# A change to a kernel

A Trainium2 kernel in Tile for eight cores. Each change is traced through the code before it is run; then its result is given, and at the end why.

## The inputs

From the reference program:

~~~python
kernel_name = 'mk_decoder_preln_d1_seqx_r4_11f102'
~~~

The reference program's inputs, by name, type and shape, before any split over the cores:

~~~text
x: bfloat16 [32, 256, 256]
ctx_1024: bfloat16 [32, 256, 256]
L0_attn_ln1_w: bfloat16 [256]
L0_attn_ln1_b: bfloat16 [256]
L0_attn_ln2_w: bfloat16 [256]
L0_attn_ln2_b: bfloat16 [256]
L0_attn_att_tmk: bfloat16 [1, 1, 256]
L0_attn_att_tmv: bfloat16 [1, 1, 256]
L0_attn_att_tmr: bfloat16 [1, 1, 256]
L0_attn_time_decay: bfloat16 [256]
L0_attn_time_first: bfloat16 [256]
L0_attn_Wk: bfloat16 [256, 256]
L0_attn_Wv: bfloat16 [256, 256]
L0_attn_Wr: bfloat16 [256, 256]
L0_attn_Wo: bfloat16 [256, 256]
L0_attn_ffn_tmk: bfloat16 [1, 1, 256]
L0_attn_ffn_tmr: bfloat16 [1, 1, 256]
L0_attn_Wkey: bfloat16 [1024, 256]
L0_attn_Wrec: bfloat16 [256, 256]
L0_attn_Wval: bfloat16 [256, 1024]
L0_ffn_U1: bfloat16 [256, 64]
L0_ffn_V1: bfloat16 [64, 1024]
L0_ffn_b1: bfloat16 [1024]
L0_ffn_U2: bfloat16 [1024, 64]
L0_ffn_V2: bfloat16 [64, 256]
L0_ffn_b2: bfloat16 [256]
~~~

## The kernel

This version passes the check below.

~~~python
import random
import numpy as np
import concourse.bass as bass
from concourse import mybir
from concourse.masks import make_identity
F = mybir.ActivationFunctionType
A = mybir.AluOpType
X = mybir.AxisListType.X
BF = mybir.dt.bfloat16
FP = mybir.dt.float32
EPS = 1e-5
P = 128
NS = 4
T = 256
BIAS = {1: 0, 2: 0, 3: 0, 4: 0}
C = 256
CORES = ("core_a", "core_b", "hbm")
def input_shard_spec():
    return {"x": (CORES, None, None), "ctx_1024": (CORES, None, None)}
def _tables():
    p = np.arange(P)
    r = p // 16
    mask = np.zeros((1, 512), np.float32)
    mp = np.zeros((P, 7, 256), np.float32)
    for L in range(1, 8):
        mask[0, (8 + L) * 8:(8 + L) * 8 + L] = -1e18
        mask[0, 128 + L * 8:128 + L * 8 + 8 - L] = -1e18
        for c in range(P):
            mp[c, L - 1, 128 + c if c // 16 >= L else (8 - L) * 16 + c] = 1.0
    mask[0, 256:448] = mask[0, 0:192]
    e8 = np.zeros((P, 8), np.float32)
    e8[p, r] = 1.0
    return mask, mp.reshape(P, -1), e8
class Ap:
    def __init__(self, tile, steps, stand):
        self.tile, self.steps, self.stand = tile, steps, stand
    def _step(self, f, stand):
        return Ap(self.tile, self.steps + [f], stand)
    def __getitem__(self, k):
        try:
            st = self.stand[k]
        except IndexError:
            st = self.stand
        return self._step(lambda a: a[k], st)
    def rearrange(self, p, **kw):
        return self._step(lambda a: a.rearrange(p, **kw), self.stand.reshape(self.stand.shape[0], -1))
    def unsqueeze(self, d):
        return self._step(lambda a: a.unsqueeze(d), self.stand)
    def to_broadcast(self, sh):
        return self._step(lambda a: a.to_broadcast(sh), np.broadcast_to(np.int8(0), sh))
    @property
    def n(self):
        return max(1, self.stand.size // self.stand.shape[0]) if self.stand.ndim else 1
    def real(self):
        a = self.tile.real()
        for f in self.steps:
            a = f(a)
        return a
class Tl:
    def __init__(self, pool, shape, dt, kw, psum):
        self.pool, self.shape, self.dt, self.kw, self.psum = pool, shape, dt, kw, psum
        self.tag = (id(pool), kw.get("tag", kw["name"]))
        self.bufs = kw.get("bufs", pool.bufs)
        self._r = None
        self.left = 0
        self.free_at = 0.0
    def __getitem__(self, k):
        return Ap(self, [lambda a: a[k]], np.broadcast_to(np.int8(0), self.shape)[k])
    def real(self):
        if self._r is None:
            self._r = self.pool.pool.tile(self.shape, self.dt, **self.kw)
        return self._r
class Pl:
    def __init__(self, pool, bufs, psum=False):
        self.pool, self.bufs, self.psum = pool, bufs, psum
    def tile(self, shape, dt, **kw):
        return Tl(self, shape, dt, kw, self.psum)
class Op:
    pass
class Planner:
    HOP = 190
    def __init__(self):
        self.ops, self.last_w, self.readers, self.group = [], {}, {}, 0
    def add(self, eng, fn, outs, ins, dur, lat=0, table=None, dma=False):
        o = Op()
        o.eng, o.fn, o.dur, o.lat, o.table, o.group = eng, fn, dur, lat, table, self.group
        o.tiles, o.deps, o.succ = [], set(), []
        o.dma = dma
        for t in ins:
            o.deps.update(self.last_w.get(t, ()))
        for t in outs:
            rd, ws = self.readers.get(t, ()), self.last_w.get(t, [])
            o.deps.update(rd)
            if not (dma and t not in ins):
                o.deps.update(ws)
            else:
                o.deps.update(w for w in ws if not w.dma)
        o.deps.discard(o)
        for t in outs:
            self.last_w[t] = self.last_w.get(t, []) + [o] if dma else [o]
            self.readers[t] = []
        for t in ins:
            self.readers.setdefault(t, []).append(o)
        for t in set(outs) | set(ins):
            if isinstance(t, Tl):
                o.tiles.append(t)
                t.left += 1
        o.i = len(self.ops)
        self.ops.append(o)
        return o
    def plan(self, bias):
        ops = self.ops
        for o in ops:
            for d in o.deps:
                d.succ.append(o)
        for o in reversed(ops):
            o.cp = o.dur + o.lat + max((q.cp + (0 if q.eng == o.eng else self.HOP) for q in o.succ), default=0)
        rnd = random.Random(bias.get("seed", 0))
        amp = bias.get("amp", 0)
        for o in ops:
            o.prio = o.cp + bias.get(o.group, 0) + rnd.uniform(0, amp)
        prio = lambda o: o.prio
        queues = {}
        for o in ops:
            for t in o.tiles:
                q = queues.setdefault(t.tag, [])
                if t not in q:
                    q.append(t)
        where = {t: (q, k) for q in queues.values() for k, t in enumerate(q)}
        for o in ops:
            o.need = len(o.deps)
            o.ready = 0.0
        cand = {}
        free, table, order = {}, [None], []
        for o in ops:
            if o.need == 0:
                cand.setdefault(o.eng, []).append(o)
        def slot_time(o):
            t0 = 0.0
            for t in o.tiles:
                q, k = where[t]
                if k >= t.bufs:
                    p = q[k - t.bufs]
                    for z in q[:k - t.bufs + 1]:
                        if z.left:
                            return None
                    t0 = max(t0, p.free_at)
            return t0
        n = 0
        while n < len(ops):
            best = None
            for e, cs in cand.items():
                f = free.get(e, 0.0)
                rs = []
                for o in cs:
                    st = slot_time(o)
                    if st is not None:
                        rs.append((max(o.ready, st), o))
                if not rs:
                    continue
                t = max(f, min(r for r, _ in rs))
                if best is None or t < best[0]:
                    best = (t, e, rs)
            assert best is not None, "no instruction can go"
            t, e, rs = best
            pick, pk = None, None
            for r, o in rs:
                if r <= t + 30:
                    sw = o.table is not None and o.table != table[0]
                    key = (prio(o) - (2500 if sw else 0), -o.i)
                    if pk is None or key > pk:
                        pick, pk, pr = o, key, max(r, t)
            o = pick
            d = o.dur
            if o.table is not None and o.table != table[0]:
                d += 1283
                table[0] = o.table
            o.start, end = pr, pr + d
            free[e] = end
            cand[e].remove(o)
            for tl in o.tiles:
                tl.left -= 1
                tl.free_at = max(tl.free_at, end + o.lat + self.HOP)
            for q in o.succ:
                q.need -= 1
                q.ready = max(q.ready, end + o.lat + (0 if q.eng == e else self.HOP))
                if q.need == 0:
                    cand.setdefault(q.eng, []).append(q)
            order.append(o)
            n += 1
        self.span = max(free.values())
        return order
def _real(a):
    return a.real() if isinstance(a, Ap) else a
class Rec:
    def __init__(self, plan, name, eng, dma=None):
        self.plan, self.name, self.eng = plan, name, eng
    def __getattr__(self, op):
        def call(*a, **kw):
            f = getattr(self.eng, op)
            aps = [v for v in list(a) + list(kw.values()) if isinstance(v, Ap)]
            out = kw["out"] if "out" in kw else a[0]
            ins = [v for v in aps if v is not out]
            acc = op == "matmul" and not kw.get("start")
            outs = [out.tile] if isinstance(out, Ap) else []
            dur, lat, table = self.cost(op, out, ins, a, kw)
            self.plan.add(self.name, lambda: f(*[_real(v) for v in a], **{k: _real(v) for k, v in kw.items()}),
                          outs, [v.tile for v in ins if not (op == "dma_start" and v.tile in outs)] + (outs if acc else []), dur, lat, table,
                          op == "dma_start")
        return call
    def cost(self, op, out, ins, a, kw):
        n = out.n if isinstance(out, Ap) else 256
        psum = any(v.tile.psum for v in ins)
        wide = any(v.tile.dt == FP and v.n > 8 for v in ins + ([out] if isinstance(out, Ap) else []))
        ptr = sum(v.n == 1 for v in ins)
        big = max([v.n for v in ins], default=n)
        if op == "dma_start":
            size = n * 256
            return (560, 1700 + size // 300, None) if self.name == "G" else (400, 1600 + size // 300, None)
        if self.name == "PE":
            return (10 if n <= 8 else 20 + 0.55 * n), 0, None
        if self.name == "S":
            f = [v for v in a if isinstance(v, F)][0]
            tab = {F.Exp: 0, F.Gelu_apprx_tanh: 11}.get(f)
            return (51 if psum else 93) + 0.833 * n + 93 * ptr, 0, tab
        if self.name == "G":
            if op == "memset":
                return 60, 0, None
            if any(v is A.pow for v in a):
                return 320 + 165 * n, 0, None
            return ((70 + 2.25 * n if op == "tensor_tensor" else 4.6 * n) if n > 8 else 165), 0, None
        if op == "tensor_tensor_scan":
            return 60 + 2.05 * n, 0, None
        if op == "reciprocal":
            return 50 + 6.3 * n, 0, None
        if op in ("bn_aggr", "memset"):
            return 75, 0, None
        if op in ("bn_stats", "tensor_reduce", "scalar_tensor_tensor"):
            return 66 + 1.04 * max(big, n), 0, None
        if op in ("tensor_scalar", "tensor_copy"):
            per = (0.52 if not wide else 1.04) if psum else (0.26 if not wide else 0.52)
            return 66 + per * n + 55 * ptr, 0, None
        return 66 + (1.04 if wide or psum else 0.525) * n, 0, None
def kernel(tc, ins, outs):
    nc = tc.nc
    plan = Planner()
    SD = Rec(plan, "S", nc.scalar)
    V, G, S, PE, D = (Rec(plan, n, e) for n, e in (("V", nc.vector), ("G", nc.gpsimd), ("S", nc.scalar), ("PE", nc.tensor), ("D", nc.sync)))
    lp = nc.allow_low_precision(reason="bf16 activations, fp32 accumulation")
    lp.__enter__()
    I = {k.replace("L0_attn_", "a_").replace("L0_ffn_", "f_"): v for k, v in ins.items()}
    x, ctx = I["x"], I["ctx_1024"]
    out = outs[0]
    from contextlib import ExitStack
    es = ExitStack()
    with es:
        cp = Pl(es.enter_context(tc.sbuf_pool(name="const", bufs=1)), 1)
        wk = Pl(es.enter_context(tc.sbuf_pool(name="work", bufs=2)), 2)
        pmm = Pl(es.enter_context(tc.psum_pool(name="pmm", bufs=1)), 1, True)
        turn = [0]
        def prep_tag(n=4):
            turn[0] = (turn[0] + 1) % n
            return ("res2", "res3", "wk2", "wk3")[turn[0]]
        drp = es.enter_context(tc.tile_pool(name="dr", bufs=2, space=bass.MemoryType.DRAM))
        dr = Pl(drp, 2)
        ident = cp.pool.tile([P, P], BF, name="ident")
        make_identity(nc, ident[:])
        wn = {}
        def load_w(nm):
            R, K = I[nm].shape
            if R * K > 65536:
                t = wk.tile([P, R // P, K], BF, name="n_" + nm, tag="pwb")
            else:
                t = wk.tile([P, R // P, K], BF, name="n_" + nm, tag=f"hh{len(wn) % 4}")
            D.dma_start(out=t[:], in_=I[nm].rearrange("(o p) k -> p o k", p=P))
            wn[nm] = t
        xts = []
        def load_x(s):
            xt = cp.tile([P, 2, C], BF, name=f"xt{s}")
            D.dma_start(out=xt[:], in_=x[s].rearrange("(i p) c -> p i c", p=P))
            xts.append(xt)
        rows = cp.tile([32, P], BF, name="rows")
        vec = {}
        nrow = 0
        load_x(0)
        for nm in ("a_Wk", "a_Wv", "a_Wr"):
            load_w(nm)
        for k, nm in enumerate(("a_ln1_w", "a_ln1_b", "a_ln2_w", "a_ln2_b", "a_att_tmk", "a_att_tmv", "a_att_tmr",
                                "a_ffn_tmk", "a_ffn_tmr", "a_time_decay", "a_time_first", "f_b1")):
            ap = I[nm]
            if len(ap.shape) == 3:
                ap = ap[0, 0]
            n = ap.shape[0] // P
            (SD if k % 2 else G).dma_start(out=rows[nrow:nrow + n, :], in_=ap.rearrange("(h p) -> h p", p=P))
            vec[nm] = (nrow, n)
            nrow += n
        for s in range(1, NS):
            load_x(s)
        load_w("a_Wo")
        cts = wk.tile([P, NS * 2, C], BF, name="cts", tag="pwa")
        for s in range(NS):
            SD.dma_start(out=cts[:, 2 * s:2 * s + 2, :], in_=ctx[s].rearrange("(i p) c -> p i c", p=P))
        for nm in ("a_Wkey", "a_Wrec", "a_Wval"):
            load_w(nm)
        mask_d, mp_d, e8_d = (nc.inline_tensor(t, name=f"tbl{k}") for k, t in enumerate(_tables()))
        maskt = cp.tile([1, 512], BF, name="maskt")
        G.dma_start(maskt[:], mask_d[:])
        e8 = cp.tile([P, 8], BF, name="e8")
        G.dma_start(e8[:], e8_d[:])
        mpt = cp.tile([P, 7, 256], BF, name="mpt")
        G.dma_start(mpt[:], mp_d[:].rearrange("p (a b) -> p a b", a=7))
        u1 = cp.tile([P, 2, 64], BF, name="u1")
        D.dma_start(out=u1[:], in_=I["f_U1"].rearrange("(o p) k -> p o k", p=P))
        v1 = cp.tile([64, 1024], BF, name="v1")
        D.dma_start(out=v1[:], in_=I["f_V1"][:, :])
        u2 = cp.tile([P, 8, 64], BF, name="u2")
        D.dma_start(out=u2[:], in_=I["f_U2"].rearrange("(o p) k -> p o k", p=P))
        v2 = cp.tile([65, C], BF, name="v2")
        D.dma_start(out=v2[0:64, :], in_=I["f_V2"][:, :])
        D.dma_start(out=v2[64:65, :], in_=I["f_b2"].rearrange("(o p) -> o p", o=1))
        ones = cp.tile([1, P], BF, name="ones")
        V.memset(ones[:], 1.0)
        neghalf = cp.tile([P, 4], FP, name="neghalf")
        V.memset(neghalf[:], -0.5)
        pv = pmm.tile([P, 32], BF, name="pv", tag=prep_tag())
        PE.transpose(pv[:, :nrow], rows[:nrow, :], ident[:nrow, :nrow])
        vecs = cp.tile([P, 32], FP, name="vecs")
        V.tensor_copy(vecs[:, :nrow], pv[:, :nrow])
        def vc(nm, h):
            a, n = vec[nm]
            return vecs[:, a + h:a + h + 1]
        om = cp.tile([P, 5, 2], FP, name="om")
        a0 = vec["a_att_tmk"][0]
        V.tensor_scalar(om[:].rearrange("p a b -> p (a b)"), vecs[:, a0:a0 + 10], -1.0, 1.0, A.mult, A.add)
        wdec = cp.tile([P, 2], FP, name="wdec")
        a0 = vec["a_time_decay"][0]
        S.activation(wdec[:], vecs[:, a0:a0 + 2], F.Exp)
        V.tensor_scalar(wdec[:], wdec[:], -1.0, None, A.mult)
        uh = cp.tile([P, 2], FP, name="uh")
        a0 = vec["a_time_first"][0]
        V.tensor_scalar(uh[:], vecs[:, a0:a0 + 2], 0.5, None, A.mult)
        mw = cp.tile([P, 4, 2], FP, name="mw")
        a0, aw, ab_ = (vec[k][0] for k in ("a_ffn_tmk", "a_ln2_w", "a_ln2_b"))
        for k, m in ((0, vecs[:, a0:a0 + 2]), (2, om[:, 3, :])):
            V.tensor_tensor(mw[:, k, :], m, vecs[:, aw:aw + 2], A.mult)
            V.tensor_tensor(mw[:, k + 1, :], m, vecs[:, ab_:ab_ + 2], A.mult)
        def wtrans(nm, c, k):
            t = wn[nm]
            R = t.shape[1]
            for o0 in range(0, R, 4):
                n = min(4, R - o0)
                ps = pmm.tile([P, 512], BF, name="wtp", tag=prep_tag(k))
                for o in range(n):
                    PE.transpose(ps[:, o * P:(o + 1) * P], t[:, o0 + o, c * P:(c + 1) * P], ident[:])
                yield o0 * P, ps, n * P
        W = {}
        def wpair(nm, mixi, mixname, k):
            R = wn[nm].shape[1] * P
            wa = cp.tile([P, 2, R], BF, name="wa_" + nm)
            wb = cp.tile([P, 2, R], BF, name="wb_" + nm)
            W[nm] = (wa, wb)
            for c in range(2):
                for c0, ps, n in wtrans(nm, c, k):
                    V.tensor_scalar(wa[:, c, c0:c0 + n], ps[:, :n], vc(mixname, c), None, A.mult)
                    S.activation(wb[:, c, c0:c0 + n], ps[:, :n], F.Copy, scale=om[:, mixi, c:c + 1])
        def wsingle(nm, K, scale, k):
            wa = cp.tile([P, K // P, wn[nm].shape[1] * P], BF, name="wt_" + nm)
            W[nm] = wa
            for c in range(K // P):
                for c0, ps, n in wtrans(nm, c, k):
                    if c % 4:
                        S.activation(wa[:, c, c0:c0 + n], ps[:, :n], F.Copy, scale=scale)
                    else:
                        V.tensor_scalar(wa[:, c, c0:c0 + n], ps[:, :n], scale, None, A.mult)
        cts2 = [cp.tile([P, 16, 2 * T], BF, name=f"ct{k}") for k in range(2)]
        def cprep(k):
            ct = cts2[k]
            for s in range(2):
                for h in range(2):
                    ps = pmm.tile([P, 512], BF, name="ctp", tag=prep_tag())
                    for i in range(2):
                        PE.transpose(ps[:, i * P:(i + 1) * P], cts[:, 4 * k + 2 * s + i, h * P:(h + 1) * P], ident[:])
                    S.activation(ct[:, 8 - h, s * T:(s + 1) * T], ps[:, :T], F.Copy)
            for j in range(1, 8):
                D.dma_start(out=ct[0:P - 16 * j, j - 1, :], in_=ct[16 * j:P, 8, :])
                D.dma_start(out=ct[P - 16 * j:P, j - 1, :], in_=ct[0:16 * j, 7, :])
            for L in range(1, 8):
                D.dma_start(out=ct[0:16 * L, 8 + L, :], in_=ct[0:16 * L, 8, :])
                D.dma_start(out=ct[16 * L:P, 8 + L, :], in_=ct[0:P - 16 * L, 8, :])
        wpair("a_Wk", 0, "a_att_tmk", 4)
        wpair("a_Wv", 1, "a_att_tmv", 4)
        wpair("a_Wr", 2, "a_att_tmr", 4)
        cprep(0)
        cprep(1)
        wsingle("a_Wo", 256, 0.5, 2)
        wpair("a_Wrec", 4, "a_ffn_tmr", 2)
        wsingle("a_Wkey", 256, 1.0, 2)
        wsingle("a_Wval", 1024, 0.5, 2)
        def stats(src, nm):
            st = wk.tile([P, 2, 6], FP, name="st_" + nm)
            mv = wk.tile([P, 2, 2], FP, name="mv_" + nm)
            for i in range(2):
                V.bn_stats(st[:, i, :], src[:, i, :])
            for i in range(2):
                V.bn_aggr(mv[:, i, :], st[:, i, :])
            return mv
        def normed(src, mv, nm):
            rs = wk.tile([P, 2, 2], FP, name="rs_" + nm)
            mr = wk.tile([P, 2], FP, name="mr_" + nm)
            G.tensor_scalar(rs[:, 0, :], mv[:, :, 1], EPS, None, A.add)
            G.tensor_scalar(mr[:], mv[:, :, 0], -1.0, None, A.mult)
            G.tensor_tensor(rs[:, 0, :], rs[:, 0, :], neghalf[:, :2], A.pow)
            G.tensor_tensor(rs[:, 1, :], mr[:], rs[:, 0, :], A.mult)
            n = wk.tile([P, 2, C], BF, name="n_" + nm)
            for i in range(2):
                S.activation(n[:, i, :], src[:, i, :], F.Identity, bias=rs[:, 1, i:i + 1], scale=rs[:, 0, i:i + 1])
            return n
        def feat_major(n, nm, s):
            ps = pmm.tile([P, 2, T], BF, name="tp_" + nm, tag=f"wk{s}")
            for h in range(2):
                for i in range(2):
                    PE.transpose(ps[:, h, i * P:(i + 1) * P], n[:, i, h * P:(h + 1) * P], ident[:])
            return ps
        def chain(s):
            plan.group = s + 1
            xt = xts[s]
            mv = stats(xt, "1")
            rs = wk.tile([P, 2, 2], FP, name="rs1")
            V.tensor_scalar(rs[:, 0, :], mv[:, :, 1], EPS, None, A.add)
            V.tensor_scalar(rs[:, 1, :], mv[:, :, 1], 1.0 + EPS, EPS * EPS, A.mult, A.add)
            G.tensor_tensor(rs[:].rearrange("p a b -> p (a b)"), rs[:].rearrange("p a b -> p (a b)"), neghalf[:, :4], A.pow)
            nmr = wk.tile([P, 2], FP, name="nmr")
            V.scalar_tensor_tensor(nmr[:], mv[:, :, 0], -1.0, rs[:, 0, :], A.mult, A.mult)
            n0 = wk.tile([P, 2, C], BF, name="n0")
            n1 = wk.tile([P, 2, C], BF, name="n1")
            for i in range(2):
                V.tensor_scalar(n1[:, i, :], xt[:, i, :], mv[:, i, 0:1], rs[:, 1, i:i + 1], A.subtract, A.mult)
            ps = feat_major(n1, "1", s)
            h1 = wk.tile([P, 2, T + 2], BF, name="h1")
            for h in range(2):
                G.memset(h1[:, h, 0:2], 0.0)
                S.activation(h1[:, h, 2:], ps[:, h, :], F.Identity, bias=vc("a_ln1_b", h), scale=vc("a_ln1_w", h))
            def mixmm(ps, wab, hb, m0, N=P):
                for c in range(2):
                    PE.matmul(ps, lhsT=wab[0][:, c, m0:m0 + N], rhs=hb[:, c, 2:], start=c == 0, stop=False)
                    PE.matmul(ps, lhsT=wab[1][:, c, m0:m0 + N], rhs=hb[:, c, 1:T + 1], start=False, stop=c == 1)
            pk = pmm.tile([P, 2, T], FP, name="pk", tag=f"wk{s}")
            for m in range(2):
                mixmm(pk[:, m, :], W["a_Wk"], h1, m * P)
            ks = wk.tile([P, 2, T], FP, name="ks")
            S.activation(ks[:], pk[:], F.Copy)
            pvv = pmm.tile([P, 2, T], FP, name="pvv", tag=f"res{s}" if s < 2 else f"wk{s}")
            for m in range(2):
                mixmm(pvv[:, m, :], W["a_Wv"], h1, m * P)
            vs = wk.tile([P, 2, T], BF, name="vs")
            S.activation(vs[:], pvv[:], F.Copy)
            pr = pmm.tile([P, 2, T], FP, name="pr", tag=f"wk{s}")
            for m in range(2):
                mixmm(pr[:, m, :], W["a_Wr"], h1, m * P)
            thr = wk.tile([P, 2, T], BF, name="thr")
            S.activation(thr[:], pr[:], F.Tanh, scale=0.5)
            pp = wk.tile([P, 2, T + 1], FP, name="pp")
            G.memset(pp[:, :, 0:1], -1e38)
            for h in range(2):
                V.tensor_tensor_scan(pp[:, h, 1:], wdec[:, h:h + 1].to_broadcast([P, T]), ks[:, h, :], -1e38, A.add, A.max)
            z1 = wk.tile([P, 2, T], BF, name="z1")
            z2 = wk.tile([P, 2, T], BF, name="z2")
            z3 = wk.tile([P, 2, T], BF, name="z3")
            G.tensor_tensor(z1[:], pp[:, :, 0:T], pp[:, :, 1:], A.subtract)
            G.tensor_tensor(z2[:], ks[:], pp[:, :, 1:], A.subtract)
            G.tensor_tensor(z3[:], ks[:], pp[:, :, 0:T], A.subtract)
            e1, th, e2 = z1, z3, z2
            for h in range(2):
                S.activation(e1[:, h, :], z1[:, h, :], F.Exp, bias=wdec[:, h:h + 1])
                S.activation(th[:, h, :], z3[:, h, :], F.Tanh, bias=uh[:, h:h + 1], scale=0.5)
            S.activation(e2[:], z2[:], F.Exp)
            e2v = wk.tile([P, 2, T], BF, name="e2v")
            V.tensor_tensor(e2v[:], e2[:], vs[:], A.mult)
            ab = wk.tile([P, 2, 2, T + 2], BF, name="ab")
            G.memset(ab[:, :, :, 0:1], 0.0)
            for h in range(2):
                V.tensor_tensor_scan(ab[:, 0, h, 1:T + 1], e1[:, h, :], e2v[:, h, :], 0.0, A.mult, A.add)
                V.tensor_tensor_scan(ab[:, 1, h, 1:T + 1], e1[:, h, :], e2[:, h, :], 0.0, A.mult, A.add)
            s1 = wk.tile([P, 2, T], BF, name="s1")
            sv = wk.tile([P, 2, 2, T], BF, name="sv")
            V.tensor_scalar(s1[:], th[:], -0.5, 0.5, A.mult, A.add)
            V.tensor_scalar(sv[:, 1], th[:], 0.5, 0.5, A.mult, A.add)
            V.tensor_tensor(sv[:, 0], sv[:, 1], vs[:], A.mult)
            nd = wk.tile([P, 2, 2, T], BF, name="nd")
            for k in range(2):
                V.tensor_tensor(nd[:, k], ab[:, k, :, 0:T], s1[:], A.mult)
            V.tensor_tensor(nd[:], nd[:], sv[:], A.add)
            for h in range(2):
                V.reciprocal(nd[:, 1, h, :], nd[:, 1, h, :])
            V.tensor_scalar(thr[:], thr[:], 1.0, None, A.add)
            yy = nd[:, 0]
            V.tensor_tensor(yy, yy, thr[:], A.mult)
            V.tensor_tensor(yy, yy, nd[:, 1], A.mult)
            for i in range(2):
                S.activation(n0[:, i, :], xt[:, i, :], F.Identity, bias=nmr[:, i:i + 1], scale=rs[:, 0, i:i + 1])
            res = pmm.tile([P, 2, C], FP, name="res", tag=f"res{s}")
            for i in range(2):
                for c in range(2):
                    PE.matmul(res[:, i, :], lhsT=yy[:, c, i * P:(i + 1) * P], rhs=W["a_Wo"][:, c, :], start=i + c == 0, stop=False, skip_group_check=True)
            PE.matmul(res[:], lhsT=ident[:], rhs=n0[:], start=False, stop=True, skip_group_check=True)
            mv = stats(res, "2")
            n2 = normed(res, mv, "2")
            ps = feat_major(n2, "2", s)
            h2 = wk.tile([P, 2, T + 2], BF, name="h2")
            for h in range(2):
                G.memset(h2[:, h, 0:2], 0.0)
                S.activation(h2[:, h, 2:], ps[:, h, :], F.Identity, bias=vc("a_ln2_b", h), scale=vc("a_ln2_w", h))
            xk = wk.tile([P, 2, T], BF, name="xk")
            hB = wk.tile([P, 2, T + 2], BF, name="hB")
            for h in range(2):
                G.memset(hB[:, h, 0:2], 0.0)
                V.tensor_scalar(xk[:, h, :], ps[:, h, :], mw[:, 0, h:h + 1], mw[:, 1, h:h + 1], A.mult, A.add)
                S.activation(hB[:, h, 2:], ps[:, h, :], F.Identity, bias=mw[:, 3, h:h + 1], scale=mw[:, 2, h:h + 1])
            V.tensor_tensor(xk[:], xk[:], hB[:, :, 1:T + 1], A.add)
            prec = pmm.tile([P, 2, C], FP, name="prec", tag=f"wk{s}")
            for i in range(2):
                for c in range(2):
                    PE.matmul(prec[:, i, :], lhsT=h2[:, c, 2 + i * P:2 + (i + 1) * P], rhs=W["a_Wrec"][0][:, c, :], start=c == 0, stop=False)
                    PE.matmul(prec[:, i, :], lhsT=h2[:, c, 1 + i * P:1 + (i + 1) * P], rhs=W["a_Wrec"][1][:, c, :], start=False, stop=c == 1)
            thc = wk.tile([P, 2, C], BF, name="thc")
            S.activation(thc[:], prec[:], F.Tanh, scale=0.5)
            kk = []
            for g in range(4):
                pkk = pmm.tile([P, 2, T], FP, name="pkk", tag=f"wk{s}")
                for m in range(2):
                    for c in range(2):
                        PE.matmul(pkk[:, m, :], lhsT=W["a_Wkey"][:, c, (2 * g + m) * P:(2 * g + m + 1) * P], rhs=xk[:, c, :], start=c == 0, stop=c == 1)
                k2 = wk.tile([P, 2, T], BF, name=f"kk{g}")
                S.activation(k2[:], pkk[:], F.Relu)
                if g % 4:
                    S.activation(k2[:], k2[:], F.Square)
                else:
                    V.tensor_tensor(k2[:], k2[:], k2[:], A.mult)
                kk.append(k2)
            pkv = pmm.tile([P, 2, C], FP, name="pkv", tag=f"wk{s}")
            for c in range(8):
                for i in range(2):
                    PE.matmul(pkv[:, i, :], lhsT=kk[c // 2][:, c % 2, i * P:(i + 1) * P], rhs=W["a_Wval"][:, c, :],
                              start=c + i == 0, stop=c == 7, skip_group_check=True)
            gk = thc
            V.scalar_tensor_tensor(gk[:], thc[:], 1.0, pkv[:], A.add, A.mult)
            PE.matmul(res[:], lhsT=ident[:], rhs=xt[:], start=False, stop=False, skip_group_check=True)
            PE.matmul(res[:], lhsT=ident[:], rhs=gk[:], start=False, stop=True, skip_group_check=True)
            mv = stats(res, "3")
            n3 = normed(res, mv, "3")
            ps = feat_major(n3, "3", s)
            qT = wk.tile([P, 2, T], BF, name="qT")
            V.tensor_copy(qT[:], ps[:])
            cseq = cts2[s // 2][:, :, (s % 2) * T:(s % 2 + 1) * T]
            sc = pmm.tile([P, 2, 256], FP, name="sc", tag=f"wk{s}")
            PE.matmul(sc[:], lhsT=ones[:], rhs=maskt[:], start=True, stop=True)
            for a in range(0, 24, 4):
                prod = wk.tile([P, 4, T], BF, name="prod", bufs=5)
                t0, hq = (a, 1) if a < 16 else (a - 8, 0)
                V.tensor_tensor(prod[:], cseq[:, t0:t0 + 4, :], qT[:, hq:hq + 1, :].to_broadcast([P, 4, T]), A.mult)
                for e in range(4):
                    jj = a + e
                    k = jj if jj <= 16 else 40 - jj
                    for i in range(2):
                        PE.matmul(sc[:, i, k * 8:k * 8 + 8], lhsT=prod[:, e, i * P:(i + 1) * P], rhs=e8[:], start=False, stop=False, skip_group_check=True)
            nm = wk.tile([P, 2, 16], BF, name="nm")
            V.tensor_reduce(nm[:, :, 0:8], sc[:, :, 0:128].rearrange("p i (j r) -> p i r j", r=8), axis=X, op=A.max, negate=True)
            V.tensor_reduce(nm[:, :, 8:16], sc[:, :, 128:192].rearrange("p i (j r) -> p i r j", r=8), axis=X, op=A.max, negate=True)
            for i in range(2):
                PE.matmul(sc[:, i, 0:128], lhsT=ident[:], rhs=nm[:, i:i + 1, 0:8].to_broadcast([P, 16, 8]), start=False, stop=False, skip_group_check=True)
                PE.matmul(sc[:, i, 128:192], lhsT=ident[:], rhs=nm[:, i:i + 1, 8:16].to_broadcast([P, 8, 8]), start=False, stop=True, skip_group_check=True)
            pe = wk.tile([P, 2, 192], BF, name="pe")
            S.activation(pe[:], sc[:, :, 0:192], F.Exp, scale=0.25)
            sm = wk.tile([P, 2, 16], FP, name="sm")
            V.tensor_reduce(sm[:, :, 0:8], pe[:, :, 0:128].rearrange("p i (j r) -> p i r j", r=8), axis=X, op=A.add)
            V.tensor_reduce(sm[:, :, 8:16], pe[:, :, 128:192].rearrange("p i (j r) -> p i r j", r=8), axis=X, op=A.add)
            rsm = wk.tile([P, 2, 16], BF, name="rsm")
            V.reciprocal(rsm[:], sm[:])
            V.tensor_tensor(pe[:, :, 0:128].rearrange("p i (j r) -> p i j r", r=8), pe[:, :, 0:128].rearrange("p i (j r) -> p i j r", r=8),
                            rsm[:, :, 0:8].unsqueeze(2).to_broadcast([P, 2, 16, 8]), A.mult)
            V.tensor_tensor(pe[:, :, 128:192].rearrange("p i (j r) -> p i j r", r=8), pe[:, :, 128:192].rearrange("p i (j r) -> p i j r", r=8),
                            rsm[:, :, 8:16].unsqueeze(2).to_broadcast([P, 2, 8, 8]), A.mult)
            pem = pe[:, :, 72:128].rearrange("p i (l r) -> p i l r", r=8)[:, :, :, 0:7]
            V.tensor_tensor(pem, pem, pe[:, :, 143:192].rearrange("p i (l r) -> p i l r", r=7), A.add)
            pt = pmm.tile([P, 2, T], BF, name="pt", tag=f"wk{s}")
            for i in range(2):
                PE.transpose(pt[:, 0, i * P:(i + 1) * P], pe[:, i, 0:128], ident[:])
                PE.transpose(pt[0:8, 1, i * P:(i + 1) * P], pe[:, i, 128:136], ident[:])
            pu = wk.tile([P, 2, T], BF, name="pu")
            V.tensor_copy(pu[:, 0, :], pt[:, 0, :])
            S.activation(pu[0:8, 1, :], pt[0:8, 1, :], F.Copy)
            du = dr.tile([8, 17, T], BF, name="du")
            D.dma_start(out=du[:, 0:16, :].rearrange("r t k -> t r k"), in_=pu[:, 0, :])
            D.dma_start(out=du[:, 16, :], in_=pu[0:8, 1, :])
            pwa = wk.tile([P, 8, T], BF, name="pwa")
            pwb = wk.tile([P, 9, T], BF, name="pwb")
            D.dma_start(out=pwa[:], in_=du[:, 0:8, :].unsqueeze(1).to_broadcast([8, 16, 8, T]))
            D.dma_start(out=pwb[:], in_=du[:, 8:17, :].unsqueeze(1).to_broadcast([8, 16, 9, T]))
            V.tensor_tensor(pwa[:], pwa[:], cseq[:, 0:8, :], A.mult)
            for i in range(2):
                for t in range(8):
                    PE.matmul(res[:, i, P:2 * P], lhsT=pwa[:, t, i * P:(i + 1) * P], rhs=ident[:], start=False, stop=False, skip_group_check=True)
            V.tensor_tensor(pwb[:, 8, :], pwb[:, 8, :], cseq[:, 8, :], A.mult)
            V.tensor_tensor(pwb[:, 0:8, :], pwb[:, 0:8, :], cseq[:, 8:16, :], A.mult)
            for i in range(2):
                ts = slice(i * P, (i + 1) * P)
                PE.matmul(res[:, i, P:2 * P], lhsT=pwb[:, 0, ts], rhs=ident[:], start=False, stop=False, skip_group_check=True)
                PE.matmul(res[:, i, 0:P], lhsT=pwb[:, 8, ts], rhs=ident[:], start=False, stop=False, skip_group_check=True)
                for L in range(1, 8):
                    c0 = 16 * (8 - L)
                    PE.matmul(res[:, i, c0:], lhsT=pwb[:, L, ts], rhs=mpt[:, L - 1, c0:], start=False, stop=L == 7, skip_group_check=True)
            mv = stats(res, "4")
            n4 = normed(res, mv, "4")
            ps = feat_major(n4, "4", s)
            nT = wk.tile([P, 2, T], BF, name="nT")
            V.tensor_copy(nT[:], ps[:])
            pp1 = pmm.tile([P, 2, T], FP, name="pp1", tag=f"wk{s}")
            for c in range(2):
                PE.matmul(pp1[0:64, 0, :], lhsT=u1[:, c, :], rhs=nT[:, c, :], start=c == 0, stop=c == 1)
            p1 = wk.tile([64, T], BF, name="p1")
            S.activation(p1[:], pp1[0:64, 0, :], F.Copy)
            hh = []
            for g in range(4):
                ph = pmm.tile([P, 2, T], FP, name="ph", tag=f"wk{s - 1}" if s and g % 2 else f"wk{s}")
                h3 = wk.tile([P, 2, T], BF, name=f"hh{g}")
                for m in range(2):
                    f = 2 * g + m
                    PE.matmul(ph[:, m, :], lhsT=v1[:, f * P:(f + 1) * P], rhs=p1[:], start=m == 0, stop=True, skip_group_check=True)
                for m in range(2):
                    S.activation(h3[:, m, :], ph[:, m, :], F.Gelu_apprx_tanh, bias=vc("f_b1", 2 * g + m))
                hh.append(h3)
            pq = pmm.tile([P, 2, T], FP, name="pq", tag=f"wk{s}")
            for c in range(8):
                PE.matmul(pq[0:64, 0, :], lhsT=u2[:, c, :], rhs=hh[c // 2][:, c % 2, :], start=c == 0, stop=c == 7)
            q1 = wk.tile([65, T], BF, name="q1")
            G.memset(q1[64:65, :], 1.0)
            S.activation(q1[0:64, :], pq[0:64, 0, :], F.Copy)
            for i in range(2):
                PE.matmul(res[:, i, :], lhsT=q1[:, i * P:(i + 1) * P], rhs=v2[:], start=False, stop=True, skip_group_check=True)
            halves = range(2) if s == NS - 1 else range(1)
            w = 2 // len(halves)
            for k in halves:
                ot = wk.tile([P, w, C], BF, name=f"ot{len(halves)}{k}")
                S.activation(ot[:], res[:, k:k + w, :], F.Copy)
                gather(s, k, w, ot)
        def gather(s, k, w, ot):
            e = evs[s][k]
            def send():
                incs[s, k] = cc.remote_dma_broadcast_einops(e[:], ot[:].rearrange("p i c -> p (i c)").real(), remote_sem=cc.sems[s + k], repeat=PAT)
            def store():
                cc.wait_inc(cc.sems[s + k], incs[s, k], acquire=[e[:]])
                if w == 1:
                    nc.sync.dma_start(out=out[s::NS, k * P:(k + 1) * P, :].rearrange("r p c -> p r c"), in_=e[:])
                    return
                for rk in range(8):
                    nc.sync.dma_start(out=out[rk * NS + s].rearrange("(i p) c -> p i c", p=P),
                                      in_=e[:, rk, :].rearrange("p (i c) -> p i c", i=2))
            plan.add("G", send, [("ev", s, k)], [ot], 100, 3000 + 1500 * w)
            plan.add("D", store, [], [("ev", s, k)], 1600 * w)
        incs = {}
        PAT = "R p f -> S p R f"
        evs = [[cp.pool.tile([P, 8, 2 * C], BF, name=f"ev{s}")] for s in range(NS - 1)]
        evs.append([cp.pool.tile([P, 8, C], BF, name=f"ev{NS - 1}{k}") for k in range(2)])
        for s in range(NS):
            chain(s)
        cc = es.enter_context(tc.collective(replica_groups=[list(range(8))], shared_outs=[e[:] for es_ in evs for e in es_], sems=NS + 1))
        es.enter_context(tc.manual_schedule())
        for o in plan.plan(BIAS):
            o.fn()
~~~

## The check

Each version is built for the chip and then run in the instruction-level simulator with its race detector on. The run must end, and the outputs must be finite and agree with the reference within bounds. A version can fail by a data race, a semaphore race, a deadlock, NaN or inf, wrong values, a read of memory that it has not written, or a refusal by the build. The simulator fills memory that was never written with NaN and refuses most reads of bytes that still belong to an earlier tile. Tile gives a tile its slot at its first write; tiles of one tag take their slots in the order in which the code first writes them, while other ready work may be reordered; a deadlock over slots is found when the kernel is built.

## Change 1, to the kernel above

~~~diff
--- before.py
+++ after.py
@@ -12,7 +12,7 @@
 P = 128
 NS = 4
 T = 256
-BIAS = {1: 0, 2: 0, 3: 0, 4: 0}
+BIAS = {0: 20000, 1: 17918, 2: 11945, 3: 5973, 4: 0}
 C = 256
 CORES = ("core_a", "core_b", "hbm")
 def input_shard_spec():
@@ -269,11 +269,17 @@
         def load_w(nm):
             R, K = I[nm].shape
             if R * K > 65536:
-                t = wk.tile([P, R // P, K], BF, name="n_" + nm, tag="pwb")
+                n = R // P // 2
+                t = []
+                for k in range(2):
+                    t.append(wk.tile([P, n, K], BF, name=f"n_{nm}{k}", tag="pw", bufs=6))
+                    D.dma_start(out=t[k][:], in_=I[nm][k * n * P:(k + 1) * n * P, :].rearrange("(o p) k -> p o k", p=P))
+                wn[nm] = (R, lambda o, ks: t[o // n][:, o % n, ks])
+                return
             else:
                 t = wk.tile([P, R // P, K], BF, name="n_" + nm, tag=f"hh{len(wn) % 4}")
             D.dma_start(out=t[:], in_=I[nm].rearrange("(o p) k -> p o k", p=P))
-            wn[nm] = t
+            wn[nm] = (R, lambda o, ks: t[:, o, ks])
         xts = []
         def load_x(s):
             xt = cp.tile([P, 2, C], BF, name=f"xt{s}")
@@ -297,9 +303,9 @@
         for s in range(1, NS):
             load_x(s)
         load_w("a_Wo")
-        cts = wk.tile([P, NS * 2, C], BF, name="cts", tag="pwa")
+        cts = [wk.tile([P, 4, C], BF, name=f"cts{k}", tag="pw", bufs=6) for k in range(2)]
         for s in range(NS):
-            SD.dma_start(out=cts[:, 2 * s:2 * s + 2, :], in_=ctx[s].rearrange("(i p) c -> p i c", p=P))
+            SD.dma_start(out=cts[s // 2][:, 2 * (s % 2):2 * (s % 2) + 2, :], in_=ctx[s].rearrange("(i p) c -> p i c", p=P))
         for nm in ("a_Wkey", "a_Wrec", "a_Wval"):
             load_w(nm)
         mask_d, mp_d, e8_d = (nc.inline_tensor(t, name=f"tbl{k}") for k, t in enumerate(_tables()))
@@ -345,17 +351,16 @@
             V.tensor_tensor(mw[:, k, :], m, vecs[:, aw:aw + 2], A.mult)
             V.tensor_tensor(mw[:, k + 1, :], m, vecs[:, ab_:ab_ + 2], A.mult)
         def wtrans(nm, c, k):
-            t = wn[nm]
-            R = t.shape[1]
+            R, t = wn[nm][0] // P, wn[nm][1]
             for o0 in range(0, R, 4):
                 n = min(4, R - o0)
                 ps = pmm.tile([P, 512], BF, name="wtp", tag=prep_tag(k))
                 for o in range(n):
-                    PE.transpose(ps[:, o * P:(o + 1) * P], t[:, o0 + o, c * P:(c + 1) * P], ident[:])
+                    PE.transpose(ps[:, o * P:(o + 1) * P], t(o0 + o, slice(c * P, (c + 1) * P)), ident[:])
                 yield o0 * P, ps, n * P
         W = {}
         def wpair(nm, mixi, mixname, k):
-            R = wn[nm].shape[1] * P
+            R = wn[nm][0]
             wa = cp.tile([P, 2, R], BF, name="wa_" + nm)
             wb = cp.tile([P, 2, R], BF, name="wb_" + nm)
             W[nm] = (wa, wb)
@@ -364,11 +369,11 @@
                     V.tensor_scalar(wa[:, c, c0:c0 + n], ps[:, :n], vc(mixname, c), None, A.mult)
                     S.activation(wb[:, c, c0:c0 + n], ps[:, :n], F.Copy, scale=om[:, mixi, c:c + 1])
         def wsingle(nm, K, scale, k):
-            wa = cp.tile([P, K // P, wn[nm].shape[1] * P], BF, name="wt_" + nm)
+            wa = cp.tile([P, K // P, wn[nm][0]], BF, name="wt_" + nm)
             W[nm] = wa
             for c in range(K // P):
                 for c0, ps, n in wtrans(nm, c, k):
-                    if c % 4:
+                    if c % 2:
                         S.activation(wa[:, c, c0:c0 + n], ps[:, :n], F.Copy, scale=scale)
                     else:
                         V.tensor_scalar(wa[:, c, c0:c0 + n], ps[:, :n], scale, None, A.mult)
@@ -379,7 +384,7 @@
                 for h in range(2):
                     ps = pmm.tile([P, 512], BF, name="ctp", tag=prep_tag())
                     for i in range(2):
-                        PE.transpose(ps[:, i * P:(i + 1) * P], cts[:, 4 * k + 2 * s + i, h * P:(h + 1) * P], ident[:])
+                        PE.transpose(ps[:, i * P:(i + 1) * P], cts[k][:, 2 * s + i, h * P:(h + 1) * P], ident[:])
                     S.activation(ct[:, 8 - h, s * T:(s + 1) * T], ps[:, :T], F.Copy)
             for j in range(1, 8):
                 D.dma_start(out=ct[0:P - 16 * j, j - 1, :], in_=ct[16 * j:P, 8, :])
@@ -492,12 +497,12 @@
             V.tensor_tensor(nd[:], nd[:], sv[:], A.add)
             for h in range(2):
                 V.reciprocal(nd[:, 1, h, :], nd[:, 1, h, :])
-            V.tensor_scalar(thr[:], thr[:], 1.0, None, A.add)
+            G.tensor_scalar(thr[:], thr[:], 1.0, None, A.add)
             yy = nd[:, 0]
             V.tensor_tensor(yy, yy, thr[:], A.mult)
             V.tensor_tensor(yy, yy, nd[:, 1], A.mult)
             for i in range(2):
-                S.activation(n0[:, i, :], xt[:, i, :], F.Identity, bias=nmr[:, i:i + 1], scale=rs[:, 0, i:i + 1])
+                G.tensor_scalar(n0[:, i, :], xt[:, i, :], mv[:, i, 0:1], rs[:, 0, i:i + 1], A.subtract, A.mult)
             res = pmm.tile([P, 2, C], FP, name="res", tag=f"res{s}")
             for i in range(2):
                 for c in range(2):
@@ -550,7 +555,7 @@
             n3 = normed(res, mv, "3")
             ps = feat_major(n3, "3", s)
             qT = wk.tile([P, 2, T], BF, name="qT")
-            V.tensor_copy(qT[:], ps[:])
+            S.activation(qT[:], ps[:], F.Copy)
             cseq = cts2[s // 2][:, :, (s % 2) * T:(s % 2 + 1) * T]
             sc = pmm.tile([P, 2, 256], FP, name="sc", tag=f"wk{s}")
             PE.matmul(sc[:], lhsT=ones[:], rhs=maskt[:], start=True, stop=True)
@@ -591,24 +596,28 @@
             S.activation(pu[0:8, 1, :], pt[0:8, 1, :], F.Copy)
             du = dr.tile([8, 17, T], BF, name="du")
             D.dma_start(out=du[:, 0:16, :].rearrange("r t k -> t r k"), in_=pu[:, 0, :])
-            D.dma_start(out=du[:, 16, :], in_=pu[0:8, 1, :])
-            pwa = wk.tile([P, 8, T], BF, name="pwa")
-            pwb = wk.tile([P, 9, T], BF, name="pwb")
-            D.dma_start(out=pwa[:], in_=du[:, 0:8, :].unsqueeze(1).to_broadcast([8, 16, 8, T]))
-            D.dma_start(out=pwb[:], in_=du[:, 8:17, :].unsqueeze(1).to_broadcast([8, 16, 9, T]))
-            V.tensor_tensor(pwa[:], pwa[:], cseq[:, 0:8, :], A.mult)
-            for i in range(2):
-                for t in range(8):
-                    PE.matmul(res[:, i, P:2 * P], lhsT=pwa[:, t, i * P:(i + 1) * P], rhs=ident[:], start=False, stop=False, skip_group_check=True)
-            V.tensor_tensor(pwb[:, 8, :], pwb[:, 8, :], cseq[:, 8, :], A.mult)
-            V.tensor_tensor(pwb[:, 0:8, :], pwb[:, 0:8, :], cseq[:, 8:16, :], A.mult)
-            for i in range(2):
-                ts = slice(i * P, (i + 1) * P)
-                PE.matmul(res[:, i, P:2 * P], lhsT=pwb[:, 0, ts], rhs=ident[:], start=False, stop=False, skip_group_check=True)
-                PE.matmul(res[:, i, 0:P], lhsT=pwb[:, 8, ts], rhs=ident[:], start=False, stop=False, skip_group_check=True)
-                for L in range(1, 8):
-                    c0 = 16 * (8 - L)
-                    PE.matmul(res[:, i, c0:], lhsT=pwb[:, L, ts], rhs=mpt[:, L - 1, c0:], start=False, stop=L == 7, skip_group_check=True)
+            G.dma_start(out=du[:, 16, :], in_=pu[0:8, 1, :])
+            cuts = (0, 4, 8, 12, 17)
+            pws = []
+            for a, b in zip(cuts, cuts[1:]):
+                pw = wk.tile([P, b - a, T], BF, name=f"pw{a}", tag="pw12" if a == 12 else "pw", bufs=2 if a == 12 else 6)
+                D.dma_start(out=pw[:], in_=du[:, a:b, :].unsqueeze(1).to_broadcast([8, 16, b - a, T]))
+                pws.append(pw)
+            for (a, b), pw in zip(zip(cuts, cuts[1:]), pws):
+                n = min(b, 16) - a
+                V.tensor_tensor(pw[:, 0:n, :], pw[:, 0:n, :], cseq[:, a:a + n, :], A.mult)
+                if b == 17:
+                    V.tensor_tensor(pw[:, 4, :], pw[:, 4, :], cseq[:, 8, :], A.mult)
+                for i in range(2):
+                    for t in range(a, b):
+                        lw = pw[:, t - a, i * P:(i + 1) * P]
+                        if t < 9:
+                            PE.matmul(res[:, i, P:2 * P], lhsT=lw, rhs=ident[:], start=False, stop=False, skip_group_check=True)
+                        elif t == 16:
+                            PE.matmul(res[:, i, 0:P], lhsT=lw, rhs=ident[:], start=False, stop=False, skip_group_check=True)
+                        else:
+                            c0 = 16 * (16 - t)
+                            PE.matmul(res[:, i, c0:], lhsT=lw, rhs=mpt[:, t - 9, c0:], start=False, stop=False, skip_group_check=True)
             mv = stats(res, "4")
             n4 = normed(res, mv, "4")
             ps = feat_major(n4, "4", s)
@@ -649,14 +658,10 @@
                 incs[s, k] = cc.remote_dma_broadcast_einops(e[:], ot[:].rearrange("p i c -> p (i c)").real(), remote_sem=cc.sems[s + k], repeat=PAT)
             def store():
                 cc.wait_inc(cc.sems[s + k], incs[s, k], acquire=[e[:]])
-                if w == 1:
-                    nc.sync.dma_start(out=out[s::NS, k * P:(k + 1) * P, :].rearrange("r p c -> p r c"), in_=e[:])
-                    return
-                for rk in range(8):
-                    nc.sync.dma_start(out=out[rk * NS + s].rearrange("(i p) c -> p i c", p=P),
-                                      in_=e[:, rk, :].rearrange("p (i c) -> p i c", i=2))
+                for i in range(w):
+                    nc.sync.dma_start(out=out[s::NS, (k + i) * P:(k + i + 1) * P, :].rearrange("r p c -> p r c"), in_=e[:, :, i * C:(i + 1) * C])
             plan.add("G", send, [("ev", s, k)], [ot], 100, 3000 + 1500 * w)
-            plan.add("D", store, [], [("ev", s, k)], 1600 * w)
+            plan.add("D", store, [], [("ev", s, k)], 400 * w, 3000)
         incs = {}
         PAT = "R p f -> S p R f"
         evs = [[cp.pool.tile([P, 8, 2 * C], BF, name=f"ev{s}")] for s in range(NS - 1)]
~~~

### Trace

**Step 1. The hunks in order.**
- `BIAS`: planner priorities per group, now with an entry for group 0 (preparation).
- `load_w`: a large weight becomes two half tiles on tag `pw`, `bufs=6`; `wn[nm]` becomes a pair of row count and accessor.
- `cts`: two tiles on `pw` instead of one on `pwa`.
- `wtrans`, `wpair`, `wsingle`: use the pair; the engine choice is now `c % 2`.
- `cprep`: index into `cts[k]`.
- `thr` plus one and `n0` move to GpSimd; `n0` reads `mv` instead of `nmr`.
- `qT` is evacuated by ScalarE.
- `du[:, 16, :]` is written from the GpSimd queue; `pwa`/`pwb` become four tiles by `cuts`; `stop` is always False.
- `store`: `w` DMAs; planner duration and latency change.

**Step 2. `BIAS`.** `o.prio = o.cp + bias.get(o.group, 0) + ...` changes only the choice among operations whose `need` is 0. Each is emitted after its dependencies, so the emitted order stays topological. Could the slot rule then find nothing to emit? `slot_time` requires every tile in `q[:k - t.bufs + 1]` to be finished. Queue order is code order: preparation, then streams 0 to 3. No earlier stream's data depends on a later stream, so the rule always points backwards.

**Step 3. Weight halves.** The 256x256 weights give 65536, which is not above the limit, so they take the `else` branch. `a_Wkey` is 1024x256: R//P = 8, n = 4, rows 0–511 and 512–1023, tiles [128,4,256]. Row block 0 maps to `t[0][:,0]`, block 4 to `t[1][:,0]`, block 7 to `t[1][:,3]`. `a_Wval` is 256x1024: R//P = 2, n = 1, tiles [128,1,1024]; `t(1, slice(896,1024))` reads `t[1][:,0,896:1024]`. `t` and `n` are locals of each `load_w` call, so the lambdas do not share them. The `hh` tag count still goes by `len(wn)`, which is assigned in the same order. `wn[nm][0]` is R, giving the same `wa` widths as before.

**Step 4. `cts`.** Stream s=3 writes `cts[1][:, 2:4]`. `cprep(1)` with s=1, i=1 reads `cts[1][:, 3]`, the former index 4+2+1 = 7. Streams 0 and 1 fill all four chunks of `cts[0]`, and streams 2 and 3 fill `cts[1]`. No chunk is left unwritten.

**Step 5. Space.** Each `pw` tile is 4·256·2 = 2048 bytes, or 1·1024·2 = 2048. Six make 12288; two `pw12` of 5·256·2 = 2560 make 5120; the sum is 17408. The old `pwa` took 2·4096 and `pwb` 2·4608, also 17408. The growth is zero.

**Step 6. Slots of `pw`.** Planner order: `cts0`, `cts1`, Wkey0, Wkey1, Wval0, Wval1 are indices 0–5; stream s has 6+3s to 8+3s. Stream 0's index 6 needs index 0 finished, and index 8 needs 0 to 2. Stream 1's index 11 needs 0 to 5. Stream 2's index 14 needs up to 8, which is stream 0. Stream 3's 17 needs up to 11.

The real first-write order of the six preparation tiles may differ, because cts loads are on `S` and weights on `D`. Could a stream tile then wait on a weight read emitted later? Stream 0's `pw0` comes from `du`, from `pu`, from `qT`, from `res` after `gk`. That uses `pkv` and `pkk`, which read all of `a_Wval` and `a_Wkey`; their transposes are already emitted. Only `cts1` is not on stream 0's path. Its readers are preparation transposes that need nothing from a chain, so a wait on it makes no cycle where they are already emitted. Among streams the planner keeps live tiles within six consecutive indices. The residual risk is a first-write order far out of index order.

**Step 7. `n0` on GpSimd.** Is `mv` still the first statistic? `mv = stats(res, "2")` comes after the `n0` loop, so it is `mv_1`. The result (x − mean)·rs[:,0] equals the former rs·x − mean·rs. All operands are in SBUF and both pointer scalars are FP32. `mv_1` now lives until `n0`, as `rs1` already did with two buffers, so stream 2 waits on stream 0 only. `nmr` is written and never read, which harms no value.

`thr` on GpSimd is in place in SBUF, between ScalarE's write and VectorE's read. `Rec` lists `thr` as output and input, so both edges exist; Tile supplies the semaphores.

**Step 8. `qT`.** `ps` is bf16 in PSUM, and `qT` is bf16 in SBUF. The Trainium skill's PSUM page lets ScalarE read any dtype at element alignment. The output is SBUF, so the four-byte write rule does not apply.

**Step 9. `du` from two queues.** D writes rows 0–15, G writes row 16. Can a `pw` load run ahead of G's write? In the planner `last_w[du]` becomes a list of both writes, since a DMA appends, and every load takes both as dependencies. The DMA page says only the completion semaphore orders a dependent DMA; Tile tracks `du` and emits those waits. G's DMA is a plain bf16 copy, allowed on SWDGE, and its source `pu[0:8,1,:]` is written by the ScalarE copy just before.

**Step 10. The weighted sum.** First trip a=0,b=4: n=4, `cseq[0:4]`, t=0..3 with `ident` into columns 128–255. Trip a=8,b=12: t=8 uses `ident`; t=9 has c0=112 and `mpt[:,0,112:]`, 144 columns on both sides, matching old L=1. Last trip a=12,b=17: n=4, `cseq[12:16]`; slot 4 is multiplied by `cseq[8]`; t=15 has c0=16 and `mpt[:,6]`, old L=7; t=16 goes to columns 0–127. Every t from 0 to 16 appears once. `res` is one 2 KiB bank and no `start` is set.

**Step 11. The missing `stop=True`.** `stats(res, "4")` now reads after matmuls with `stop=False`. Does that change a value? The PSUM page states that `last_mm` has no observable effect and permits a synchronised mid-group read. The VectorE read depends on the last matmul through `res`. Separately, `sc` is read by `tensor_reduce` straight after `stop=False` matmuls, so such a read is already exercised.

**Step 12. `store`.** For w=2, `e` is [128,8,512]; i=1 sends columns 256–511 to rows 128–255 of `out[s::4]`, which is eight entries. `ot` was flattened as "(i c)", so the halves match. For w=1, k=1: i=0 sends 0–255 to rows 128–255. `wait_inc` precedes both DMAs with `acquire=[e[:]]`. The store depends on ("ev", s, k), so it stays behind its send. All cores share one linear order, so the shorter planned duration creates no circular wait.

**Step 13. Weighing.** Indices, shapes, bytes and dependencies all close. The riskiest new access is the `pw` load from `du` filled by two queues; it closes on `self.last_w[t] = self.last_w.get(t, []) + [o] if dma else [o]` together with Tile's own tracking. What remains is slot order on `pw`, a deadlock if it occurs. The forecast is a pass.

Verdict before the run: it passes the check (chance of passing: 83 in 100).

### Result

The version passed the check.

## Why change 1 passed

A near version was refused by the build:

~~~text
ValueError: Not enough space for pool "work" with 124.5625 kb per partition, max_allocated=0 in MemoryType.SB. There was 113.5 kb per partition left
Pool allocated at kernel.py:258
~~~

From that version to this one (the hunks that bear on the fault; 4 others are left out):

~~~diff
--- before.py
+++ after.py
@@ -270,9 +270,15 @@
             R, K = I[nm].shape
             if R * K > 65536:
-                t = wk.tile([P, R // P, K], BF, name="n_" + nm, tag="nat", bufs=2)
+                n = R // P // 2
+                t = []
+                for k in range(2):
+                    t.append(wk.tile([P, n, K], BF, name=f"n_{nm}{k}", tag="pw", bufs=6))
+                    D.dma_start(out=t[k][:], in_=I[nm][k * n * P:(k + 1) * n * P, :].rearrange("(o p) k -> p o k", p=P))
+                wn[nm] = (R, lambda o, ks: t[o // n][:, o % n, ks])
+                return
             else:
                 t = wk.tile([P, R // P, K], BF, name="n_" + nm, tag=f"hh{len(wn) % 4}")
             D.dma_start(out=t[:], in_=I[nm].rearrange("(o p) k -> p o k", p=P))
-            wn[nm] = t
+            wn[nm] = (R, lambda o, ks: t[:, o, ks])
         xts = []
         def load_x(s):
@@ -298,7 +304,7 @@
             load_x(s)
         load_w("a_Wo")
-        cts = wk.tile([P, NS * 2, C], BF, name="cts", tag="cts", bufs=1)
+        cts = [wk.tile([P, 4, C], BF, name=f"cts{k}", tag="pw", bufs=6) for k in range(2)]
         for s in range(NS):
-            SD.dma_start(out=cts[:, 2 * s:2 * s + 2, :], in_=ctx[s].rearrange("(i p) c -> p i c", p=P))
+            SD.dma_start(out=cts[s // 2][:, 2 * (s % 2):2 * (s % 2) + 2, :], in_=ctx[s].rearrange("(i p) c -> p i c", p=P))
         for nm in ("a_Wkey", "a_Wrec", "a_Wval"):
             load_w(nm)
~~~

Space in pool `work` is where this could most easily have broken. The streams need six `pw` slots, each 4·256·2 = 2048 bytes, plus two `pw12` slots of 2560. The line that holds it is `name=f"n_{nm}{k}", tag="pw", bufs=6`, with the same tag on the two `cts` halves. Each half weight is 4·256·2 or 1·1024·2 = 2048 bytes, exactly one existing slot, so preparation adds nothing.

The near version put these tiles under tags of their own: `tag="nat", bufs=2` takes 2·4096 bytes and `tag="cts", bufs=1` takes 4096, together 12288 bytes or 12 kb. Its message asks for 124.5625 kb with 113.5 left, 11.0625 too much. Taking off 12 gives 112.5625, which fits with 0.9375 to spare. That subtraction is worked out here; the message prints no breakdown by tag.

The rule comes from the language: tiles of one tag share `bufs` slots sized to the largest, and a new tag adds its own. Against the passing kernel, 12288 + 5120 = 17408 bytes replaces 8192 + 9216 = 17408.

Sharing stays safe because preparation comes first in the tag's order, and `if z.left:` keeps a later tile back until the planned users are emitted.

The trace in hindsight. The forecast was right. Step 5 decided it: 12288 + 5120 against the former 17408 bytes recounts correctly, and the near version's refusal shows that this total was the tight one, although step 13 named the `pw` load from `du` as riskiest. The pass settles, for this build and simulator run, step 6's residual doubt over first-write order on `pw`, step 9's two queues writing `du`, and step 11's read after `stop=False`. None of this was shown on a chip: not run.

To carry over. When a large staging tile is split or retagged in a nearly full pool, add up slots times largest tile for each tag before and after. Pieces that match an existing slot's size under its tag cost nothing, while a new tag costs its full size.
